# A change to a kernel

A Trainium2 kernel in Tile for eight cores. Each change is traced through the code before it is run; then its result is given, and at the end why.

## The inputs

From the reference program:

~~~python
kernel_name = 'mk_adaln_d1_jaxref_r8_ed65a6'
_drawn_inputs = setup_float32
def setup_float32(seed: int=0):
    np.random.seed(seed)
    _w = jnp.asarray
    def _L0_attn_setup():
        import jax, jax.numpy as jnp
        import numpy as np
        H = 512
        D = H // 4
        key = jax.random.key(0)
        k1, k2, k3, k4, k5 = jax.random.split(key, 5)
        x = jax.random.normal(k1, (4, 512, H), dtype=jnp.float32)
        s_in = 1.0 / np.sqrt(H)
        Wqkv = jax.random.normal(k2, (H, 3 * D), dtype=jnp.float32) * s_in
        bqkv = jax.random.normal(k3, (3 * D,), dtype=jnp.float32) * 0.01
        Wo = jax.random.normal(k4, (D, H), dtype=jnp.float32) * (1.0 / np.sqrt(D))
        bo = jax.random.normal(k5, (H,), dtype=jnp.float32) * 0.01
        return {'x': x, 'Wqkv': Wqkv, 'bqkv': bqkv, 'Wo': Wo, 'bo': bo}
    _L0_attn_in = _L0_attn_setup()
    def _L0_ffn_setup():
        import jax, jax.numpy as jnp
        import numpy as np
        NUM_EXPERTS = 4
        HIDDEN = 512
        RANK = 8
        ALPHA = 8.0
        SCALE = ALPHA / RANK
        key = jax.random.key(0)
        ks = jax.random.split(key, 6)
        B, T, H, E, R = (4, 512, HIDDEN, NUM_EXPERTS, RANK)
        x = jax.random.normal(ks[0], (B, T, H), dtype=jnp.float32)
        W_up = jax.random.normal(ks[1], (H, H), dtype=jnp.float32) / np.sqrt(H)
        gate_w = jax.random.normal(ks[2], (E, H), dtype=jnp.float32) / np.sqrt(H)
        expert_bias = jnp.zeros((E,), dtype=jnp.float32)
        lora_A = jax.random.normal(ks[3], (E, R, H), dtype=jnp.float32) / np.sqrt(H)
        lora_B = jax.random.normal(ks[4], (E, H, R), dtype=jnp.float32) * 0.01
        return {'x': x, 'W_up': W_up, 'gate_w': gate_w, 'expert_bias': expert_bias, 'lora_A': lora_A, 'lora_B': lora_B}
    _L0_ffn_in = _L0_ffn_setup()
    _L0_c = _w((lambda *s: np.random.randn(*s).astype(np.float32) * 0.05)(4, 512))
    _L0_wmod = _w((lambda *s: np.random.randn(*s).astype(np.float32) * 0.05)(512, 6 * 512) * 512 ** (-0.5))
    _d = {'L0_attn_x': _L0_attn_in['x'], 'L0_attn_Wqkv': _L0_attn_in['Wqkv'], 'L0_attn_bqkv': _L0_attn_in['bqkv'], 'L0_attn_Wo': _L0_attn_in['Wo'], 'L0_attn_bo': _L0_attn_in['bo'], 'L0_ffn_W_up': _L0_ffn_in['W_up'], 'L0_ffn_gate_w': _L0_ffn_in['gate_w'], 'L0_ffn_expert_bias': _L0_ffn_in['expert_bias'], 'L0_ffn_lora_A': _L0_ffn_in['lora_A'], 'L0_ffn_lora_B': _L0_ffn_in['lora_B'], 'L0_c': _L0_c, 'L0_wmod': _L0_wmod}
    _x0 = _d['L0_attn_x']
    _d['L0_attn_x'] = jax.random.normal(jax.random.fold_in(jax.random.key(0), 1), (4, 512, 512), dtype=_x0.dtype)
    del _x0
    return _d
def setup_float32(seed=0):
    import zlib
    import numpy as np
    out = dict(_drawn_inputs(seed))
    spreads = {'L0_ffn_expert_bias': (0.0, 0.8)}
    factors = {'L0_attn_Wqkv': 2.671,
     'L0_attn_bqkv': 8.0,
     'L0_attn_Wo': 2.689,
     'L0_attn_bo': 8.0,
     'L0_ffn_gate_w': 8.0,
     'L0_ffn_lora_A': 8.0,
     'L0_ffn_lora_B': 8.0}
    for name, (base, spread) in spreads.items():
        noise = np.random.default_rng([zlib.crc32(name.encode()), seed]).standard_normal(out[name].shape)
        drawn = base * np.exp(spread * noise) if base else spread * noise
        out[name] = jnp.asarray(drawn.astype(out[name].dtype))
    for name, factor in factors.items():
        out[name] = (out[name] * factor).astype(out[name].dtype)
    return out
def setup_inputs():
    return {k: jnp.asarray(v).astype(jnp.bfloat16) for k, v in setup_float32(0).items()}
~~~

## The kernel

This version passes the check below.

~~~python
import concourse.bass as bass
import concourse.tile as tile
from concourse import mybir
from concourse.masks import make_identity
from concourse.libnrt import (
    PhysicalAddress,
    get_dma_mask_from_physical,
    logical_to_physical_core_id,
)
BF = mybir.dt.bfloat16
HF = mybir.dt.float16
F32 = mybir.dt.float32
U32 = mybir.dt.uint32
AF = mybir.ActivationFunctionType
OP = mybir.AluOpType
AX = mybir.AxisListType
ET = mybir.EngineType
P = 128
H = 512
EPS = 1e-5
def input_shard_spec():
    b = ("core_a", "core_b")
    return {"L0_attn_x": (b, None, None), "L0_c": (b, None)}
def kernel(tc, ins, outs):
    nc = tc.nc
    ins = {k: v[:] for k, v in ins.items()}
    x = ins["L0_attn_x"][0]
    c = ins["L0_c"][0]
    wmod = ins["L0_wmod"]
    out = outs[0][:].flatten_outer_dims()
    with (
        tc.sbuf_pool(name="const", bufs=1) as cp,
        tc.sbuf_pool(name="work", bufs=2) as wp,
        tc.psum_pool(name="ptr", bufs=2) as ptr,
        tc.psum_pool(name="pmm", bufs=4) as pmm,
        tc.psum_pool(name="psm", bufs=1) as psm,
    ):
        stage = [cp.tile([P, 8, H], BF, name=f"stage{t}") for t in range(2)]
        with tc.collective(
            replica_groups=[list(range(8))], shared_outs=[s[:] for s in stage], sems=2
        ) as cc:
            body(tc, nc, ins, x, c, wmod, out, cp, wp, ptr, pmm, psm, stage, cc)
def body(tc, nc, ins, x, c, wmod, out, cp, wp, ptr, pmm, psm, stage, cc):
    half = nc.partition_id() % 2
    c_sb = cp.tile([P, 4], BF, name="c_sb")
    nc.sync.dma_start(out=c_sb[:], in_=c.rearrange("(p k) -> p k", k=4))
    x_sb = cp.tile([P, 4, H], BF, name="x_sb")
    for t in range(4):
        nc.sync.dma_start(out=x_sb[:, t, :], in_=x[t * P : (t + 1) * P, :])
    wm = []
    wv = wmod.rearrange("(p k) n -> p k n", k=4)
    for j in range(6):
        wm.append(cp.tile([P, 4, H], BF, name=f"wm{j}"))
    for j in (0, 1):
        nc.sync.dma_start(out=wm[j][:], in_=wv[:, :, j * H : (j + 1) * H])
    wqkv = cp.tile([P, 4, 384], BF, name="wqkv")
    nc.sync.dma_start(
        out=wqkv[:], in_=ins["L0_attn_Wqkv"].rearrange("(p k) n -> p k n", k=4)
    )
    bqkv = cp.tile([P, 3], BF, name="bqkv")
    nc.gpsimd.dma_start(
        out=bqkv[:], in_=ins["L0_attn_bqkv"].rearrange("(k p) -> p k", p=P)
    )
    wo = cp.tile([P, H], BF, name="wo")
    nc.sync.dma_start(out=wo[:], in_=ins["L0_attn_Wo"])
    nc.sync.dma_start(out=wm[2][:], in_=wv[:, :, 2 * H : 3 * H])
    wup = cp.tile([P, 4, H], BF, name="wup")
    nc.sync.dma_start(
        out=wup[:], in_=ins["L0_ffn_W_up"].rearrange("(p q) h -> p q h", q=4)
    )
    for j in (5, 3, 4):
        nc.sync.dma_start(out=wm[j][:], in_=wv[:, :, j * H : (j + 1) * H])
    ga36 = cp.tile([36, H], BF, name="ga36")
    nc.gpsimd.dma_start(
        out=ga36[0:32, :], in_=ins["L0_ffn_lora_A"].flatten_outer_dims()
    )
    nc.gpsimd.dma_start(out=ga36[32:36, :], in_=ins["L0_ffn_gate_w"])
    lb = cp.tile([P, 4, 4, 8], BF, name="lb")
    nc.gpsimd.dma_start(
        out=lb[:], in_=ins["L0_ffn_lora_B"].rearrange("e (p q) r -> p e q r", q=4)
    )
    bo_bc = cp.tile([P, H], BF, name="bo_bc")
    nc.gpsimd.dma_start(
        out=bo_bc[:],
        in_=ins["L0_attn_bo"].rearrange("(o c) -> o c", o=1).broadcast_to([P, H]),
    )
    eb_bc = cp.tile([P, 4], BF, name="eb_bc")
    nc.gpsimd.dma_start(
        out=eb_bc[:],
        in_=ins["L0_ffn_expert_bias"].rearrange("(o c) -> o c", o=1).broadcast_to([P, 4]),
    )
    xq = cp.tile([P, 2, H], BF, name="xq")
    nc.gpsimd.dma_start(
        out=xq[:],
        in_=x[bass.ds(half * 256, 256), :].rearrange("(t p) c -> p t c", p=P),
    )
    ident = cp.tile([P, P], HF, name="ident")
    make_identity(nc, ident[:])
    mhalf = cp.tile([P, 4], F32, name="mhalf")
    nc.gpsimd.memset(mhalf[:], -0.5)
    eidx = cp.tile([P, 4, 8], F32, name="eidx")
    for e in range(4):
        nc.gpsimd.memset(eidx[:, e, :], float(e))
    lg = [cp.tile([P, 8], F32, name=f"lg{t}") for t in range(2)]
    for t in range(2):
        nc.gpsimd.memset(lg[t][:], -3.0e38)
    sg = cp.tile([P, 4], F32, name="sg")
    nc.scalar.activation(sg[:], c_sb[:], AF.Exp, scale=-1.0)
    nc.vector.tensor_scalar_add(sg[:], sg[:], 1.0)
    nc.vector.reciprocal(sg[:], sg[:])
    sc = cp.tile([P, 4], HF, name="sc")
    nc.vector.tensor_mul(sc[:], sg[:], c_sb[:])
    xh = cp.tile([P, 4, H], HF, name="xh")
    mv = cp.tile([P, 4, 2], F32, name="mv")
    rs = cp.tile([P, 4], F32, name="rs")
    for t in range(4):
        st = wp.tile([P, 6], F32, name="st")
        nc.vector.bn_stats(st[:], x_sb[:, t, :])
        nc.vector.bn_aggr(mv[:, t, :], st[:])
        nc.gpsimd.tensor_scalar_add(rs[:, t : t + 1], mv[:, t, 1:2], EPS)
        nc.gpsimd.tensor_tensor(
            rs[:, t : t + 1], rs[:, t : t + 1], mhalf[:, 0:1], op=OP.pow
        )
        nc.vector.tensor_scalar(
            xh[:, t, :], x_sb[:, t, :], mv[:, t, 0:1], rs[:, t : t + 1],
            op0=OP.subtract, op1=OP.mult,
        )
    def mod_cols(j):
        ps = psm.tile([P, 4], F32, name="modps")
        wj = wm[j][:].rearrange("p k (n q) -> p k q n", q=4)
        for q in range(4):
            for k in range(4):
                nc.tensor.matmul(
                    ps[:, q : q + 1], wj[:, k, q, :], sc[:, k : k + 1],
                    start=(k == 0), stop=(k == 3),
                )
        return ps
    def clampg(ps, g):
        a = wp.tile([P, 4], F32, name="cla")
        b = wp.tile([P, 4], F32, name="clb")
        m = wp.tile([P, 4], F32, name="clm")
        nc.vector.tensor_copy(m[:], ps[:])
        nc.vector.scalar_tensor_tensor(
            a[:], m[:], -1.0, m[:], op0=OP.mult, op1=OP.max
        )
        nc.vector.tensor_scalar_max(a[:], a[:], 0.25)
        nc.vector.tensor_scalar(b[:], m[:], 0.0, 2.0, op0=OP.is_ge, op1=OP.mult)
        nc.vector.scalar_tensor_tensor(
            g[:], b[:], -1.0, a[:], op0=OP.add, op1=OP.mult
        )
    sa = cp.tile([P, 4], F32, name="sa")
    nc.vector.tensor_copy(sa[:], mod_cols(0)[:])
    ca = cp.tile([P, 4], F32, name="ca")
    nc.vector.tensor_scalar_add(ca[:], mod_cols(1)[:], 1.0)
    hT = cp.tile([P, 4, H], HF, name="hT")
    for q in range(4):
        tp = ptr.tile([P, H], HF, name="tp")
        for t in range(4):
            nc.tensor.transpose(
                tp[:, t * P : (t + 1) * P],
                xh[:, t, :].rearrange("p (n q) -> p q n", q=4)[:, q, :],
                ident[:],
            )
        if q % 2 == 0:
            nc.vector.tensor_scalar(
                hT[:, q, :], tp[:], ca[:, q : q + 1], sa[:, q : q + 1],
                op0=OP.mult, op1=OP.add,
            )
        else:
            nc.scalar.activation(
                hT[:, q, :], tp[:], AF.Identity,
                scale=ca[:, q : q + 1], bias=sa[:, q : q + 1],
            )
    def proj(lo):
        ps = pmm.tile([P, H], F32, name="mm")
        for k in range(4):
            nc.tensor.matmul(
                ps[:], wqkv[:, k, lo : lo + P], hT[:, k, :],
                start=(k == 0), stop=(k == 3),
            )
        return ps
    bq = cp.tile([P, 3], F32, name="bq")
    nc.vector.tensor_copy(bq[:], bqkv[:])
    kT = cp.tile([P, H], HF, name="kT")
    qT = cp.tile([P, 256], HF, name="qT")
    kps = proj(P)
    nc.scalar.activation(kT[:], kps[:], AF.Identity, bias=bq[:, 1:2])
    qps = proj(0)
    nc.vector.tensor_scalar_add(
        qT[:], qps[:, bass.ds(half * 256, 256)], bq[:, 0:1]
    )
    v = cp.tile([P, 4, P], HF, name="v")
    vps = pmm.tile([P, 4, P], F32, name="mm")
    for t in range(4):
        for k in range(4):
            nc.tensor.matmul(
                vps[:, t, :], hT[:, k, t * P : (t + 1) * P], wqkv[:, k, 256:384],
                start=(k == 0), stop=(k == 3),
            )
    nc.vector.tensor_copy(v[:], vps[:])
    gaf = cp.tile([P, 4], HF, name="gaf")
    clampg(mod_cols(2), gaf)
    ga_ps = pmm.tile([P, 4, P], F32, name="mm")
    for q in range(4):
        nc.tensor.matmul(
            ga_ps[:, q, :], gaf[:, q : q + 1].broadcast_to([P, P]), ident[:],
            start=True, stop=True,
        )
    ga_bc = cp.tile([P, H], F32, name="ga_bc")
    nc.scalar.copy(ga_bc[:].rearrange("p (n q) -> p q n", q=4), ga_ps[:])
    wog = cp.tile([P, H], HF, name="wog")
    nc.gpsimd.tensor_mul(wog[:], wo[:], ga_bc[:])
    xb = cp.tile([P, 2, H], F32, name="xb")
    bog = cp.tile([P, H], F32, name="bog")
    nc.gpsimd.tensor_mul(bog[:], bo_bc[:], ga_bc[:])
    for t in range(2):
        nc.gpsimd.tensor_add(xb[:, t, :], xq[:, t, :], bog[:])
    gbf = cp.tile([P, 4], F32, name="gbf")
    clampg(mod_cols(5), gbf)
    wupg = cp.tile([P, 4, H], HF, name="wupg")
    for q in range(4):
        nc.gpsimd.tensor_scalar_mul(wupg[:, q, :], wup[:, q, :], gbf[:, q : q + 1])
    wuT = cp.tile([P, 4, H], HF, name="wuT")
    for k in range(4):
        tp = ptr.tile([P, H], HF, name="tp")
        for q in range(4):
            nc.tensor.transpose(
                tp[:, q * P : (q + 1) * P],
                wupg[:, q, :].rearrange("p (n k) -> p k n", k=4)[:, k, :],
                ident[:],
            )
        nc.scalar.copy(wuT[:, k, :], tp[:])
    ga36h = cp.tile([36, H], HF, name="ga36h")
    nc.gpsimd.tensor_copy(ga36h[:], ga36[:])
    aT = cp.tile([P, 4, 36], HF, name="aT")
    tpa = ptr.tile([P, 4, 36], HF, name="tp")
    for k in range(4):
        nc.tensor.transpose(
            tpa[:, k, :],
            ga36h[:].rearrange("p (n k) -> p k n", k=4)[:, k, :],
            ident[0:36, 0:36],
        )
    nc.scalar.copy(aT[:], tpa[:])
    lbg = cp.tile([P, 4, 4, 8], HF, name="lbg")
    for q in range(4):
        nc.gpsimd.tensor_scalar_mul(lbg[:, q], lb[:, :, q, :], gbf[:, q : q + 1])
    bT = cp.tile([32, 4, P], HF, name="bT")
    tpb = ptr.tile([32, 4, P], HF, name="tp")
    for q in range(4):
        nc.tensor.transpose(
            tpb[:, q, :], lbg[:, q].rearrange("p e r -> p (e r)"), ident[:]
        )
    nc.scalar.copy(bT[:], tpb[:])
    sb = cp.tile([P, 4], F32, name="sb")
    nc.vector.tensor_copy(sb[:], mod_cols(3)[:])
    cb = cp.tile([P, 4], F32, name="cb")
    nc.vector.tensor_scalar_add(cb[:], mod_cols(4)[:], 1.0)
    scale = float(1.0 / (128.0**0.5))
    y = [cp.tile([P, H], BF, name=f"y{t}") for t in range(2)]
    for t in range(2):
        sps = pmm.tile([P, H], F32, name="mm")
        nc.tensor.matmul(
            sps[:], qT[:, t * P : (t + 1) * P], kT[:], start=True, stop=True
        )
        mx = wp.tile([P, 1], F32, name="mx")
        nc.vector.reduce_max(mx[:], sps[:], axis=AX.X)
        nmx = wp.tile([P, 1], F32, name="nmx")
        nc.vector.tensor_scalar_mul(nmx[:], mx[:], -scale)
        pr = wp.tile([P, H], HF, name="pr")
        zs = wp.tile([P, 1], F32, name="zs")
        nc.scalar.activation(
            pr[:], sps[:], AF.Exp, bias=nmx[:], scale=scale, accum_out=zs[:]
        )
        rz = wp.tile([P, 1], F32, name="rz")
        nc.vector.reciprocal(rz[:], zs[:])
        tp = ptr.tile([P, 4, P], HF, name="tp")
        for k in range(4):
            nc.tensor.transpose(tp[:, k, :], pr[:, k * P : (k + 1) * P], ident[:])
        pT = wp.tile([P, 4, P], HF, name="pT")
        nc.vector.tensor_copy(pT[:], tp[:])
        ops_ = pmm.tile([P, P], F32, name="mm")
        for k in range(4):
            nc.tensor.matmul(
                ops_[:], pT[:, k, :], v[:, k, :], start=(k == 0), stop=(k == 3)
            )
        o = wp.tile([P, P], HF, name="o")
        nc.vector.tensor_scalar_mul(o[:], ops_[:], rz[:])
        tpo = ptr.tile([P, P], HF, name="tp")
        nc.tensor.transpose(tpo[:], o[:], ident[:])
        oT = wp.tile([P, P], HF, name="oT")
        nc.scalar.activation(oT[:], tpo[:], AF.Identity, bias=bq[:, 2:3])
        aps = pmm.tile([P, H], F32, name="mm")
        nc.tensor.matmul(aps[:], oT[:], wog[:], start=True, stop=True)
        x1 = wp.tile([P, H], F32, name="x1")
        nc.vector.tensor_add(x1[:], aps[:], xb[:, t, :])
        st = wp.tile([P, 6], F32, name="st")
        nc.vector.bn_stats(st[:], x1[:])
        m2 = wp.tile([P, 2], F32, name="m2")
        nc.vector.bn_aggr(m2[:], st[:])
        r2 = wp.tile([P, 1], F32, name="r2")
        nc.gpsimd.tensor_scalar_add(r2[:], m2[:, 1:2], EPS)
        nc.gpsimd.tensor_tensor(r2[:], r2[:], mhalf[:, 0:1], op=OP.pow)
        xh2 = wp.tile([P, H], HF, name="xh2")
        nc.vector.tensor_scalar(
            xh2[:], x1[:], m2[:, 0:1], r2[:], op0=OP.subtract, op1=OP.mult
        )
        h2 = wp.tile([P, 4, P], HF, name="h2")
        tp2 = ptr.tile([P, 4, P], HF, name="tp")
        for k in range(4):
            nc.tensor.transpose(
                tp2[:, k, :],
                xh2[:].rearrange("p (n k) -> p k n", k=4)[:, k, :],
                ident[:],
            )
        for k in range(4):
            if k % 2 == 0:
                nc.vector.tensor_scalar(
                    h2[:, k, :], tp2[:, k, :], cb[:, k : k + 1], sb[:, k : k + 1],
                    op0=OP.mult, op1=OP.add,
                )
            else:
                nc.scalar.activation(
                    h2[:, k, :], tp2[:, k, :], AF.Identity,
                    scale=cb[:, k : k + 1], bias=sb[:, k : k + 1],
                )
        zp = psm.tile([P, 36], F32, name="zp")
        for k in range(4):
            nc.tensor.matmul(
                zp[:], h2[:, k, :], aT[:, k, :], start=(k == 0), stop=(k == 3)
            )
        fps = pmm.tile([P, H], F32, name="mm")
        for k in range(4):
            nc.tensor.matmul(
                fps[:], h2[:, k, :], wuT[:, k, :], start=(k == 0), stop=False
            )
        nc.vector.tensor_add(lg[t][:, 0:4], zp[:, 32:36], eb_bc[:])
        m8 = wp.tile([P, 8], F32, name="m8")
        i8 = wp.tile([P, 8], U32, name="i8")
        nc.vector.max(m8[:], lg[t][:])
        nc.vector.max_index(i8[:], m8[:], lg[t][:])
        fi = wp.tile([P, 1], F32, name="fi")
        nc.vector.tensor_copy(fi[:], i8[:, 0:1])
        zm = wp.tile([P, 32], HF, name="zm")
        nc.vector.scalar_tensor_tensor(
            zm[:], eidx[:].rearrange("p e r -> p (e r)"), fi[:], zp[:, 0:32],
            op0=OP.is_equal, op1=OP.mult,
        )
        tpz = ptr.tile([32, P], HF, name="tp")
        nc.tensor.transpose(tpz[:], zm[:], ident[:])
        zT = wp.tile([32, P], HF, name="zT")
        nc.vector.tensor_copy(zT[:], tpz[:])
        nc.tensor.matmul(
            fps[:], zT[:], bT[:].rearrange("p q n -> p (q n)"), start=False, stop=True
        )
        nc.vector.tensor_add(
            y[t][:].rearrange("p (n q) -> p q n", q=4),
            fps[:].rearrange("p (q n) -> p q n", q=4),
            x1[:].rearrange("p (n q) -> p q n", q=4),
        )
        gather(tc, nc, cc, t, y[t], stage[t], out)
def gather(tc, nc, cc, t, y, stage, out):
    def phys(arm, r):
        return logical_to_physical_core_id(
            arm.logical - arm.logical % 8 + r, arm.node_id_4
        )
    for arm in tc.SwitchCoreId([ET.Pool, ET.SP], n=512):
        rank = arm.logical % 8
        dst = phys(arm, 0)
        if rank:
            pa = PhysicalAddress.from_phys(dst, node_id=arm.node_id_4)
            cc.remote_dma(
                stage[:, rank, :],
                y[:],
                remote_sem=cc.sems[t],
                pid=pa.pnc,
                routing_id=pa.rid,
                dma_engine_mask=get_dma_mask_from_physical(phys(arm, rank), dst),
            )
        else:
            n = sum(
                get_dma_mask_from_physical(phys(arm, r), dst).bit_count()
                for r in range(1, 8)
            )
            if t == 0:
                cc.wait_entry_barrier(synchronizes=[stage[:]])
            cc.wait_inc(cc.sems[t], n, acquire=[stage[:]])
            nc.sync.dma_start(out=out[t * P : (t + 1) * P, :], in_=y[:])
            for r in range(1, 8):
                row = (r * 2 + t) * P
                nc.sync.dma_start(out=out[row : row + P, :], in_=stage[:, r, :])
~~~

## The check

Each version is built for the chip and then run in the instruction-level simulator with its race detector on. The run must end, and the outputs must be finite and agree with the reference within bounds. A version can fail by a data race, a semaphore race, a deadlock, NaN or inf, wrong values, a read of memory that it has not written, or a refusal by the build. The simulator fills memory that was never written with NaN and refuses most reads of bytes that still belong to an earlier tile. Tile gives a tile its slot at its first write; tiles of one tag take their slots in the order in which the code first writes them, while other ready work may be reordered; a deadlock over slots is found when the kernel is built. The race detector takes semaphore waits and drains, with what follows from them, as order. Queue order serves between TensorE's matmuls and transposes, except in the row-tile case below; on another engine it does not order a compute instruction's write after an earlier compute instruction's read, whatever the distance. It also counts as data races, when nothing orders them, two engines on one PSUM bank and 32-partition quadrant, reads included; two matmuls from different row tiles of one tiling mode into one bank and quadrant; and two Pool instructions in which different Q7 cores both read or both write the same 16 partitions, the cores being counted from each operand's start partition. A wait on an engine's compute instruction covers its earlier compute instructions. Most reads of SBUF or PSUM bytes last written under another tensor's name are refused, padding included.

## Change 1, to the kernel above

~~~diff
--- before.py
+++ after.py
@@ -18,373 +18,423 @@
 P = 128
 H = 512
 EPS = 1e-5
+ZS = 1.0 / 32.0
 def input_shard_spec():
     b = ("core_a", "core_b")
-    return {"L0_attn_x": (b, None, None), "L0_c": (b, None)}
+    return {
+        "L0_attn_x": (b, None, None),
+        "L0_wmod": (None, ("core_a", "core_b", "hbm")),
+    }
 def kernel(tc, ins, outs):
     nc = tc.nc
     ins = {k: v[:] for k, v in ins.items()}
-    x = ins["L0_attn_x"][0]
-    c = ins["L0_c"][0]
-    wmod = ins["L0_wmod"]
     out = outs[0][:].flatten_outer_dims()
     with (
         tc.sbuf_pool(name="const", bufs=1) as cp,
         tc.sbuf_pool(name="work", bufs=2) as wp,
-        tc.psum_pool(name="ptr", bufs=2) as ptr,
-        tc.psum_pool(name="pmm", bufs=4) as pmm,
-        tc.psum_pool(name="psm", bufs=1) as psm,
+        tc.psum_pool(name="pmm", bufs=8) as pp,
     ):
-        stage = [cp.tile([P, 8, H], BF, name=f"stage{t}") for t in range(2)]
+        stage = [
+            [cp.tile([P, H], BF, name=f"st{t}_{r}") for r in range(1, 8)]
+            for t in range(2)
+        ]
+        every = cp.tile([4, 8, 384], HF, name="every")
+        shared = [every[:]] + [s[:] for row in stage for s in row]
         with tc.collective(
-            replica_groups=[list(range(8))], shared_outs=[s[:] for s in stage], sems=2
+            replica_groups=[list(range(8))], shared_outs=shared, sems=15
         ) as cc:
-            body(tc, nc, ins, x, c, wmod, out, cp, wp, ptr, pmm, psm, stage, cc)
-def body(tc, nc, ins, x, c, wmod, out, cp, wp, ptr, pmm, psm, stage, cc):
-    half = nc.partition_id() % 2
-    c_sb = cp.tile([P, 4], BF, name="c_sb")
-    nc.sync.dma_start(out=c_sb[:], in_=c.rearrange("(p k) -> p k", k=4))
-    x_sb = cp.tile([P, 4, H], BF, name="x_sb")
-    for t in range(4):
-        nc.sync.dma_start(out=x_sb[:, t, :], in_=x[t * P : (t + 1) * P, :])
-    wm = []
-    wv = wmod.rearrange("(p k) n -> p k n", k=4)
-    for j in range(6):
-        wm.append(cp.tile([P, 4, H], BF, name=f"wm{j}"))
-    for j in (0, 1):
-        nc.sync.dma_start(out=wm[j][:], in_=wv[:, :, j * H : (j + 1) * H])
-    wqkv = cp.tile([P, 4, 384], BF, name="wqkv")
-    nc.sync.dma_start(
-        out=wqkv[:], in_=ins["L0_attn_Wqkv"].rearrange("(p k) n -> p k n", k=4)
-    )
-    bqkv = cp.tile([P, 3], BF, name="bqkv")
-    nc.gpsimd.dma_start(
-        out=bqkv[:], in_=ins["L0_attn_bqkv"].rearrange("(k p) -> p k", p=P)
-    )
-    wo = cp.tile([P, H], BF, name="wo")
-    nc.sync.dma_start(out=wo[:], in_=ins["L0_attn_Wo"])
-    nc.sync.dma_start(out=wm[2][:], in_=wv[:, :, 2 * H : 3 * H])
-    wup = cp.tile([P, 4, H], BF, name="wup")
-    nc.sync.dma_start(
-        out=wup[:], in_=ins["L0_ffn_W_up"].rearrange("(p q) h -> p q h", q=4)
-    )
-    for j in (5, 3, 4):
-        nc.sync.dma_start(out=wm[j][:], in_=wv[:, :, j * H : (j + 1) * H])
-    ga36 = cp.tile([36, H], BF, name="ga36")
-    nc.gpsimd.dma_start(
-        out=ga36[0:32, :], in_=ins["L0_ffn_lora_A"].flatten_outer_dims()
-    )
-    nc.gpsimd.dma_start(out=ga36[32:36, :], in_=ins["L0_ffn_gate_w"])
-    lb = cp.tile([P, 4, 4, 8], BF, name="lb")
-    nc.gpsimd.dma_start(
-        out=lb[:], in_=ins["L0_ffn_lora_B"].rearrange("e (p q) r -> p e q r", q=4)
-    )
-    bo_bc = cp.tile([P, H], BF, name="bo_bc")
-    nc.gpsimd.dma_start(
-        out=bo_bc[:],
-        in_=ins["L0_attn_bo"].rearrange("(o c) -> o c", o=1).broadcast_to([P, H]),
-    )
-    eb_bc = cp.tile([P, 4], BF, name="eb_bc")
-    nc.gpsimd.dma_start(
-        out=eb_bc[:],
-        in_=ins["L0_ffn_expert_bias"].rearrange("(o c) -> o c", o=1).broadcast_to([P, 4]),
-    )
-    xq = cp.tile([P, 2, H], BF, name="xq")
-    nc.gpsimd.dma_start(
-        out=xq[:],
-        in_=x[bass.ds(half * 256, 256), :].rearrange("(t p) c -> p t c", p=P),
-    )
+            with tc.manual_schedule():
+                body(tc, nc, ins, out, cp, wp, pp, every, stage, cc)
+def body(tc, nc, ins, out, cp, wp, pp, every, stage, cc):
+    pid = nc.partition_id()
+    V, S, G, T, D = nc.vector, nc.scalar, nc.gpsimd, nc.tensor, nc.sync
+    def ps(name, shape=(P, H), dt=F32):
+        return pp.tile(list(shape), dt, name="mm")
+    warm = cp.tile([P, H], HF, name="warm")
+    V.memset(warm[:], 0.0)
+    ones = cp.tile([P, P], HF, name="ones")
+    V.memset(ones[:], 1.0)
     ident = cp.tile([P, P], HF, name="ident")
     make_identity(nc, ident[:])
-    mhalf = cp.tile([P, 4], F32, name="mhalf")
-    nc.gpsimd.memset(mhalf[:], -0.5)
     eidx = cp.tile([P, 4, 8], F32, name="eidx")
     for e in range(4):
-        nc.gpsimd.memset(eidx[:, e, :], float(e))
-    lg = [cp.tile([P, 8], F32, name=f"lg{t}") for t in range(2)]
-    for t in range(2):
-        nc.gpsimd.memset(lg[t][:], -3.0e38)
-    sg = cp.tile([P, 4], F32, name="sg")
-    nc.scalar.activation(sg[:], c_sb[:], AF.Exp, scale=-1.0)
-    nc.vector.tensor_scalar_add(sg[:], sg[:], 1.0)
-    nc.vector.reciprocal(sg[:], sg[:])
-    sc = cp.tile([P, 4], HF, name="sc")
-    nc.vector.tensor_mul(sc[:], sg[:], c_sb[:])
+        V.memset(eidx[:, e, :], float(e))
+    row40 = cp.tile([1, 40], BF, name="row40")
+    V.memset(row40[:], 0.0)
+    V.memset(row40[:, 36:40], -3.0e38)
+    def dummy(n):
+        w = ps("warmps")
+        for _ in range(n):
+            T.matmul(w[:], warm[:, 0:P], warm[:], start=True, stop=True)
+    c_sb = cp.tile([P, 4, 4], BF, name="c_sb")
+    D.dma_start(out=c_sb[:], in_=ins["L0_c"].rearrange("b (p k) -> p b k", k=4))
+    wm = cp.tile([P, 4, 384], BF, name="wm")
+    D.dma_start(out=wm[:], in_=ins["L0_wmod"].rearrange("(p k) n -> p k n", k=4))
+    x_sb = cp.tile([P, 4, H], BF, name="x_sb")
+    x = ins["L0_attn_x"][0]
+    half = pid % 2
+    oth = (pid + 1) % 2
+    for t in range(4):
+        base = (half if t < 2 else oth) * 256 + (t % 2) * P
+        D.dma_start(out=x_sb[:, t, :], in_=x[bass.ds(base, P), :])
+    wqkv = cp.tile([P, 4, 384], BF, name="wqkv")
+    D.dma_start(
+        out=wqkv[:], in_=ins["L0_attn_Wqkv"].rearrange("(p k) n -> p k n", k=4)
+    )
+    bq3 = cp.tile([3, P], BF, name="bq3")
+    D.dma_start(out=bq3[:], in_=ins["L0_attn_bqkv"].rearrange("(k p) -> k p", p=P))
+    wo = cp.tile([P, H], BF, name="wo")
+    D.dma_start(out=wo[:], in_=ins["L0_attn_Wo"])
+    bo4 = cp.tile([4, H], BF, name="bo4")
+    D.dma_start(
+        out=bo4[:],
+        in_=ins["L0_attn_bo"].rearrange("(o c) -> o c", o=1).broadcast_to([4, H]),
+    )
+    wup = cp.tile([P, 4, H], BF, name="wup")
+    D.dma_start(out=wup[:], in_=ins["L0_ffn_W_up"].rearrange("(p q) h -> p q h", q=4))
+    ga36 = cp.tile([36, H], BF, name="ga36")
+    D.dma_start(out=ga36[0:32, :], in_=ins["L0_ffn_lora_A"].flatten_outer_dims())
+    D.dma_start(out=ga36[32:36, :], in_=ins["L0_ffn_gate_w"])
+    lb = cp.tile([P, 4, 4, 8], BF, name="lb")
+    D.dma_start(
+        out=lb[:], in_=ins["L0_ffn_lora_B"].rearrange("e (p q) r -> p e q r", q=4)
+    )
+    D.dma_start(
+        out=row40[:, 32:36], in_=ins["L0_ffn_expert_bias"].rearrange("(o c) -> o c", o=1)
+    )
+    dummy(6)
+    sg = cp.tile([P, 4, 4], F32, name="sg")
+    S.activation(sg[:], c_sb[:], AF.Exp, scale=-1.0)
+    V.tensor_scalar_add(sg[:], sg[:], 1.0)
+    V.reciprocal(sg[:], sg[:])
+    sc = cp.tile([P, 4, 4], HF, name="sc")
+    V.tensor_mul(sc[:], sg[:], c_sb[:])
+    mps = ps("mps", (4, 384))
+    for k in range(4):
+        T.matmul(mps[:], sc[:, :, k], wm[:, k, :], start=(k == 0), stop=(k == 3))
+    mine = cp.tile([4, 384], HF, name="mine")
+    S.copy(mine[:], mps[:])
+    n = cc.remote_dma_broadcast_einops(
+        every[:], mine[:], remote_sem=cc.sems[0], repeat="R p f -> S p R f"
+    )
+    dummy(4)
     xh = cp.tile([P, 4, H], HF, name="xh")
+    xT = cp.tile([P, 4, H], HF, name="xT")
     mv = cp.tile([P, 4, 2], F32, name="mv")
     rs = cp.tile([P, 4], F32, name="rs")
-    for t in range(4):
-        st = wp.tile([P, 6], F32, name="st")
-        nc.vector.bn_stats(st[:], x_sb[:, t, :])
-        nc.vector.bn_aggr(mv[:, t, :], st[:])
-        nc.gpsimd.tensor_scalar_add(rs[:, t : t + 1], mv[:, t, 1:2], EPS)
-        nc.gpsimd.tensor_tensor(
-            rs[:, t : t + 1], rs[:, t : t + 1], mhalf[:, 0:1], op=OP.pow
-        )
-        nc.vector.tensor_scalar(
-            xh[:, t, :], x_sb[:, t, :], mv[:, t, 0:1], rs[:, t : t + 1],
-            op0=OP.subtract, op1=OP.mult,
-        )
-    def mod_cols(j):
-        ps = psm.tile([P, 4], F32, name="modps")
-        wj = wm[j][:].rearrange("p k (n q) -> p k q n", q=4)
+    nm = cp.tile([P, 4], F32, name="nm")
+    def ln_stats(t):
+        st = wp.tile([P, 6], F32, name="st1")
+        V.bn_stats(st[:], x_sb[:, t, :])
+        V.bn_aggr(mv[:, t, :], st[:])
+        V.tensor_scalar(
+            rs[:, t : t + 1], mv[:, t, 1:2], EPS, -0.5, op0=OP.add, op1=OP.pow
+        )
+    def ln_norm(t):
+        if t < 3:
+            V.scalar_tensor_tensor(
+                nm[:, t : t + 1], mv[:, t, 0:1], -1.0, rs[:, t : t + 1],
+                op0=OP.mult, op1=OP.mult,
+            )
+            S.activation(
+                xh[:, t, :], x_sb[:, t, :], AF.Identity,
+                scale=rs[:, t : t + 1], bias=nm[:, t : t + 1],
+            )
+        else:
+            V.tensor_scalar(
+                xh[:, t, :], x_sb[:, t, :], mv[:, t, 0:1], rs[:, t : t + 1],
+                op0=OP.subtract, op1=OP.mult,
+            )
+    def ln_tr(t):
+        tp = ps("tp", (P, 4, P), HF)
         for q in range(4):
-            for k in range(4):
-                nc.tensor.matmul(
-                    ps[:, q : q + 1], wj[:, k, q, :], sc[:, k : k + 1],
-                    start=(k == 0), stop=(k == 3),
-                )
-        return ps
-    def clampg(ps, g):
-        a = wp.tile([P, 4], F32, name="cla")
-        b = wp.tile([P, 4], F32, name="clb")
-        m = wp.tile([P, 4], F32, name="clm")
-        nc.vector.tensor_copy(m[:], ps[:])
-        nc.vector.scalar_tensor_tensor(
-            a[:], m[:], -1.0, m[:], op0=OP.mult, op1=OP.max
-        )
-        nc.vector.tensor_scalar_max(a[:], a[:], 0.25)
-        nc.vector.tensor_scalar(b[:], m[:], 0.0, 2.0, op0=OP.is_ge, op1=OP.mult)
-        nc.vector.scalar_tensor_tensor(
-            g[:], b[:], -1.0, a[:], op0=OP.add, op1=OP.mult
-        )
-    sa = cp.tile([P, 4], F32, name="sa")
-    nc.vector.tensor_copy(sa[:], mod_cols(0)[:])
-    ca = cp.tile([P, 4], F32, name="ca")
-    nc.vector.tensor_scalar_add(ca[:], mod_cols(1)[:], 1.0)
-    hT = cp.tile([P, 4, H], HF, name="hT")
-    for q in range(4):
-        tp = ptr.tile([P, H], HF, name="tp")
-        for t in range(4):
-            nc.tensor.transpose(
-                tp[:, t * P : (t + 1) * P],
+            T.transpose(
+                tp[:, q, :],
                 xh[:, t, :].rearrange("p (n q) -> p q n", q=4)[:, q, :],
                 ident[:],
             )
-        if q % 2 == 0:
-            nc.vector.tensor_scalar(
-                hT[:, q, :], tp[:], ca[:, q : q + 1], sa[:, q : q + 1],
-                op0=OP.mult, op1=OP.add,
-            )
+        o = xT[:, :, t * P : (t + 1) * P]
+        if t % 2 == 0:
+            S.copy(o, tp[:])
         else:
-            nc.scalar.activation(
-                hT[:, q, :], tp[:], AF.Identity,
-                scale=ca[:, q : q + 1], bias=sa[:, q : q + 1],
-            )
-    def proj(lo):
-        ps = pmm.tile([P, H], F32, name="mm")
-        for k in range(4):
-            nc.tensor.matmul(
-                ps[:], wqkv[:, k, lo : lo + P], hT[:, k, :],
+            V.tensor_copy(o, tp[:])
+    for t in range(4):
+        ln_stats(t)
+        ln_norm(t)
+    for t in range(4):
+        ln_tr(t)
+    eb1 = cp.tile([4, 1], HF, name="eb1")
+    V.tensor_copy(eb1[:], ident[0:4, bass.ds(pid // 2, 1)])
+    eb2 = cp.tile([4, 1], HF, name="eb2")
+    V.tensor_scalar_mul(eb2[:], eb1[:], 2.0)
+    cc.wait_inc(cc.sems[0], n, acquire=[every[:]])
+    ev = every[:].rearrange("b r f -> b (r f)")
+    mp = ps("mp", (P, 6, 4))
+    def mod_cols(j):
+        w = ev[:, j * H : (j + 1) * H].rearrange("b (n q) -> b q n", q=4)
+        for q in range(4):
+            T.matmul(mp[:, j, q : q + 1], w[:, q, :], eb1[:], start=True, stop=True)
+    mod_cols(1)
+    mod_cols(0)
+    ca1 = cp.tile([P, 4], F32, name="ca1")
+    V.tensor_scalar_add(ca1[:], mp[:, 1, :], 1.0)
+    sa16 = cp.tile([P, 4], HF, name="sa16")
+    V.tensor_copy(sa16[:], mp[:, 0, :])
+    for j in (5, 4, 3):
+        mod_cols(j)
+    wq = cp.tile([P, 4, 384], HF, name="wq")
+    for k in range(4):
+        if k % 2 == 0:
+            V.tensor_scalar_mul(wq[:, k, :], wqkv[:, k, :], ca1[:, k : k + 1])
+        else:
+            S.activation(wq[:, k, :], wqkv[:, k, :], AF.Copy, scale=ca1[:, k : k + 1])
+    bps = ps("bps", (P, 3))
+    T.matmul(bps[:], bq3[:], ident[0:3, 0:3], start=True, stop=False)
+    for j in range(3):
+        for k in range(4):
+            T.matmul(
+                bps[:, j : j + 1], wqkv[:, k, j * P : (j + 1) * P], sa16[:, k : k + 1],
+                start=False, stop=(j == 2 and k == 3),
+            )
+    bq = cp.tile([P, 2], F32, name="bq")
+    V.tensor_copy(bq[:], bps[:, 0:2])
+    bv = cp.tile([P, 1], HF, name="bv")
+    V.tensor_copy(bv[:], bps[:, 2:3])
+    kps = ps("kps")
+    for k in range(4):
+        T.matmul(kps[:], wq[:, k, P : 2 * P], xT[:, k, :], start=(k == 0), stop=(k == 3))
+    qps = ps("qps", (P, 256))
+    for k in range(4):
+        T.matmul(qps[:], wq[:, k, 0:P], xT[:, k, 0:256], start=(k == 0), stop=(k == 3))
+    kT = cp.tile([P, H], HF, name="kT")
+    S.activation(kT[:], kps[:], AF.Identity, bias=bq[:, 1:2])
+    qT = cp.tile([P, 256], HF, name="qT")
+    V.tensor_scalar(
+        qT[:], qps[:], bq[:, 0:1], float(1.0 / (128.0**0.5)), op0=OP.add, op1=OP.mult
+    )
+    vps = ps("vps", (P, 4, P))
+    for t in range(4):
+        for k in range(4):
+            T.matmul(
+                vps[:, t, :], xT[:, k, t * P : (t + 1) * P], wq[:, k, 256:384],
                 start=(k == 0), stop=(k == 3),
             )
-        return ps
-    bq = cp.tile([P, 3], F32, name="bq")
-    nc.vector.tensor_copy(bq[:], bqkv[:])
-    kT = cp.tile([P, H], HF, name="kT")
-    qT = cp.tile([P, 256], HF, name="qT")
-    kps = proj(P)
-    nc.scalar.activation(kT[:], kps[:], AF.Identity, bias=bq[:, 1:2])
-    qps = proj(0)
-    nc.vector.tensor_scalar_add(
-        qT[:], qps[:, bass.ds(half * 256, 256)], bq[:, 0:1]
-    )
     v = cp.tile([P, 4, P], HF, name="v")
-    vps = pmm.tile([P, 4, P], F32, name="mm")
-    for t in range(4):
-        for k in range(4):
-            nc.tensor.matmul(
-                vps[:, t, :], hT[:, k, t * P : (t + 1) * P], wqkv[:, k, 256:384],
-                start=(k == 0), stop=(k == 3),
-            )
-    nc.vector.tensor_copy(v[:], vps[:])
-    gaf = cp.tile([P, 4], HF, name="gaf")
-    clampg(mod_cols(2), gaf)
-    ga_ps = pmm.tile([P, 4, P], F32, name="mm")
+    tt = [dict() for _ in range(2)]
+    def att_scores(t):
+        d = tt[t]
+        d["s"] = ps("s")
+        T.matmul(d["s"][:], qT[:, t * P : (t + 1) * P], kT[:], start=True, stop=True)
+        d["nmx"] = wp.tile([P, 1], F32, name="nmx")
+        V.tensor_reduce(d["nmx"][:], d["s"][:], axis=AX.X, op=OP.max, negate=True)
+        d["pr"] = wp.tile([P, H], HF, name="pr")
+        d["zs"] = wp.tile([P, 1], F32, name="zs")
+        S.activation(
+            d["pr"][:], d["s"][:], AF.Exp, bias=d["nmx"][:], accum_out=d["zs"][:]
+        )
+    att_scores(0)
+    S.copy(v[:], vps[:])
+    s1 = cp.tile([4, H], HF, name="s1")
+    g1 = cp.tile([4, H], HF, name="g1")
+    gar = cp.tile([4, H], HF, name="gar")
+    gav = ev[:, 2 * H : 3 * H]
+    V.tensor_scalar(s1[:], gav, 0.0, 0.5, op0=OP.is_ge, op1=OP.subtract)
+    V.scalar_tensor_tensor(g1[:], s1[:], 2.0, gav, op0=OP.mult, op1=OP.mult)
+    V.scalar_tensor_tensor(gar[:], g1[:], 0.25, s1[:], op0=OP.max, op1=OP.mult)
+    gaps = ps("gaps")
+    T.matmul(gaps[:], eb2[:].broadcast_to([4, P]), gar[:], start=True, stop=True)
+    wog = cp.tile([P, H], HF, name="wog")
+    V.tensor_mul(wog[:], wo[:], gaps[:])
+    bog4 = cp.tile([4, H], HF, name="bog4")
+    V.tensor_mul(bog4[:], gar[:], bo4[:])
+    att_scores(1)
+    rcps = ps("rcps")
+    T.matmul(rcps[:], bv[:].broadcast_to([P, P]), wog[:], start=True, stop=False)
+    T.matmul(rcps[:], eb2[:].broadcast_to([4, P]), bog4[:], start=False, stop=True)
+    rc = cp.tile([P, H], HF, name="rc")
+    S.copy(rc[:], rcps[:])
+    gbm = cp.tile([P, 4], F32, name="gbm")
+    gbs = cp.tile([P, 4], F32, name="gbs")
+    V.tensor_copy(gbm[:], mp[:, 5, :])
+    V.tensor_scalar(gbs[:], gbm[:], 0.0, 0.5, op0=OP.is_ge, op1=OP.subtract)
+    V.scalar_tensor_tensor(gbm[:], gbs[:], 2.0, gbm[:], op0=OP.mult, op1=OP.mult)
+    V.scalar_tensor_tensor(gbm[:], gbm[:], 0.25, gbs[:], op0=OP.max, op1=OP.mult)
+    cb1 = cp.tile([P, 4], F32, name="cb1")
+    V.tensor_scalar_add(cb1[:], mp[:, 4, :], 1.0)
+    sb = cp.tile([P, 4], F32, name="sb")
+    V.tensor_copy(sb[:], mp[:, 3, :])
+    dgb = cp.tile([P, 4, P], HF, name="dgb")
     for q in range(4):
-        nc.tensor.matmul(
-            ga_ps[:, q, :], gaf[:, q : q + 1].broadcast_to([P, P]), ident[:],
-            start=True, stop=True,
-        )
-    ga_bc = cp.tile([P, H], F32, name="ga_bc")
-    nc.scalar.copy(ga_bc[:].rearrange("p (n q) -> p q n", q=4), ga_ps[:])
-    wog = cp.tile([P, H], HF, name="wog")
-    nc.gpsimd.tensor_mul(wog[:], wo[:], ga_bc[:])
-    xb = cp.tile([P, 2, H], F32, name="xb")
-    bog = cp.tile([P, H], F32, name="bog")
-    nc.gpsimd.tensor_mul(bog[:], bo_bc[:], ga_bc[:])
-    for t in range(2):
-        nc.gpsimd.tensor_add(xb[:, t, :], xq[:, t, :], bog[:])
-    gbf = cp.tile([P, 4], F32, name="gbf")
-    clampg(mod_cols(5), gbf)
-    wupg = cp.tile([P, 4, H], HF, name="wupg")
-    for q in range(4):
-        nc.gpsimd.tensor_scalar_mul(wupg[:, q, :], wup[:, q, :], gbf[:, q : q + 1])
+        G.tensor_scalar(
+            dgb[:, q, :], ident[:], gbm[:, q : q + 1], 2.0, op0=OP.mult, op1=OP.mult
+        )
     wuT = cp.tile([P, 4, H], HF, name="wuT")
-    for k in range(4):
-        tp = ptr.tile([P, H], HF, name="tp")
+    aT = cp.tile([P, 4, 36], HF, name="aT")
+    bT = cp.tile([32, H], HF, name="bT")
+    def w_aT():
+        a = ps("a", (P, 4, 36))
+        for k in range(4):
+            T.matmul(
+                a[:, k, :], ga36[:].rearrange("p (n k) -> p k n", k=4)[:, k, :],
+                ident[0:36, 0:36], start=True, stop=True,
+            )
+        S.copy(aT[:], a[:])
+    def w_bT():
+        b = ps("b", (32, 4, P))
         for q in range(4):
-            nc.tensor.transpose(
-                tp[:, q * P : (q + 1) * P],
-                wupg[:, q, :].rearrange("p (n k) -> p k n", k=4)[:, k, :],
-                ident[:],
-            )
-        nc.scalar.copy(wuT[:, k, :], tp[:])
-    ga36h = cp.tile([36, H], HF, name="ga36h")
-    nc.gpsimd.tensor_copy(ga36h[:], ga36[:])
-    aT = cp.tile([P, 4, 36], HF, name="aT")
-    tpa = ptr.tile([P, 4, 36], HF, name="tp")
-    for k in range(4):
-        nc.tensor.transpose(
-            tpa[:, k, :],
-            ga36h[:].rearrange("p (n k) -> p k n", k=4)[:, k, :],
-            ident[0:36, 0:36],
-        )
-    nc.scalar.copy(aT[:], tpa[:])
-    lbg = cp.tile([P, 4, 4, 8], HF, name="lbg")
-    for q in range(4):
-        nc.gpsimd.tensor_scalar_mul(lbg[:, q], lb[:, :, q, :], gbf[:, q : q + 1])
-    bT = cp.tile([32, 4, P], HF, name="bT")
-    tpb = ptr.tile([32, 4, P], HF, name="tp")
-    for q in range(4):
-        nc.tensor.transpose(
-            tpb[:, q, :], lbg[:, q].rearrange("p e r -> p (e r)"), ident[:]
-        )
-    nc.scalar.copy(bT[:], tpb[:])
-    sb = cp.tile([P, 4], F32, name="sb")
-    nc.vector.tensor_copy(sb[:], mod_cols(3)[:])
-    cb = cp.tile([P, 4], F32, name="cb")
-    nc.vector.tensor_scalar_add(cb[:], mod_cols(4)[:], 1.0)
-    scale = float(1.0 / (128.0**0.5))
-    y = [cp.tile([P, H], BF, name=f"y{t}") for t in range(2)]
-    for t in range(2):
-        sps = pmm.tile([P, H], F32, name="mm")
-        nc.tensor.matmul(
-            sps[:], qT[:, t * P : (t + 1) * P], kT[:], start=True, stop=True
-        )
-        mx = wp.tile([P, 1], F32, name="mx")
-        nc.vector.reduce_max(mx[:], sps[:], axis=AX.X)
-        nmx = wp.tile([P, 1], F32, name="nmx")
-        nc.vector.tensor_scalar_mul(nmx[:], mx[:], -scale)
-        pr = wp.tile([P, H], HF, name="pr")
-        zs = wp.tile([P, 1], F32, name="zs")
-        nc.scalar.activation(
-            pr[:], sps[:], AF.Exp, bias=nmx[:], scale=scale, accum_out=zs[:]
-        )
-        rz = wp.tile([P, 1], F32, name="rz")
-        nc.vector.reciprocal(rz[:], zs[:])
-        tp = ptr.tile([P, 4, P], HF, name="tp")
-        for k in range(4):
-            nc.tensor.transpose(tp[:, k, :], pr[:, k * P : (k + 1) * P], ident[:])
+            T.matmul(b[:, q, :], lb[:, :, q, :], dgb[:, q, :], start=True, stop=True)
+        S.copy(bT[:].rearrange("p (n q) -> p q n", q=4), b[:])
+    def w_up(k):
+        w = ps("w", (P, 4, P))
+        for q in range(4):
+            T.matmul(
+                w[:, q, :],
+                wup[:, q, :].rearrange("p (n k) -> p k n", k=4)[:, k, :],
+                dgb[:, q, :], start=True, stop=True,
+            )
+        S.copy(wuT[:, k, :].rearrange("p (n q) -> p q n", q=4), w[:])
+    def att_mid(t):
+        d = tt[t]
+        z = wp.tile([P, 4], F32, name="z")
+        d["z"] = z
+        z16 = wp.tile([P, 1], HF, name="z16")
+        V.tensor_scalar_mul(z16[:], d["zs"][:], ZS)
+        V.tensor_copy(z[:, 0:1], z16[:])
+        V.reciprocal(z[:, 1:2], z[:, 0:1])
+        V.scalar_tensor_tensor(
+            z[:, 2:3], z[:, 0:1], EPS, z[:, 0:1], op0=OP.mult, op1=OP.mult
+        )
+        d["dz"] = wp.tile([P, P], HF, name="dz")
+        G.tensor_scalar_mul(d["dz"][:], ident[:], z[:, 0:1])
+        d["dy"] = wp.tile([P, P], HF, name="dy")
+        G.tensor_scalar_mul(d["dy"][:], ident[:], z[:, 1:2])
+        tp = ps("tp", (P, 4, P), HF)
+        for k in range(4):
+            T.transpose(tp[:, k, :], d["pr"][:, k * P : (k + 1) * P], ident[:])
         pT = wp.tile([P, 4, P], HF, name="pT")
-        nc.vector.tensor_copy(pT[:], tp[:])
-        ops_ = pmm.tile([P, P], F32, name="mm")
-        for k in range(4):
-            nc.tensor.matmul(
-                ops_[:], pT[:, k, :], v[:, k, :], start=(k == 0), stop=(k == 3)
-            )
-        o = wp.tile([P, P], HF, name="o")
-        nc.vector.tensor_scalar_mul(o[:], ops_[:], rz[:])
-        tpo = ptr.tile([P, P], HF, name="tp")
-        nc.tensor.transpose(tpo[:], o[:], ident[:])
+        V.tensor_copy(pT[:], tp[:])
+        ops_ = ps("o", (P, P))
+        for k in range(4):
+            T.matmul(ops_[:], v[:, k, :], pT[:, k, :], start=(k == 0), stop=(k == 3))
         oT = wp.tile([P, P], HF, name="oT")
-        nc.scalar.activation(oT[:], tpo[:], AF.Identity, bias=bq[:, 2:3])
-        aps = pmm.tile([P, H], F32, name="mm")
-        nc.tensor.matmul(aps[:], oT[:], wog[:], start=True, stop=True)
-        x1 = wp.tile([P, H], F32, name="x1")
-        nc.vector.tensor_add(x1[:], aps[:], xb[:, t, :])
-        st = wp.tile([P, 6], F32, name="st")
-        nc.vector.bn_stats(st[:], x1[:])
+        S.activation(oT[:], ops_[:], AF.Copy, scale=ZS)
+        a = ps("a")
+        T.matmul(a[:], d["dz"][:], x_sb[:, t, :], start=True, stop=False)
+        T.matmul(a[:], d["dz"][:], rc[:], start=False, stop=False)
+        T.matmul(a[:], oT[:], wog[:], start=False, stop=True)
+        d["a"] = a
+    def ln2(t):
+        d = tt[t]
+        z = d["z"]
+        a = d["a"]
+        st = wp.tile([P, 6], F32, name="st2")
+        V.bn_stats(st[:], a[:])
+        xc = wp.tile([P, H], HF, name="xc")
+        d["xc"] = xc
+        S.copy(xc[:], a[:])
         m2 = wp.tile([P, 2], F32, name="m2")
-        nc.vector.bn_aggr(m2[:], st[:])
+        V.bn_aggr(m2[:], st[:])
         r2 = wp.tile([P, 1], F32, name="r2")
-        nc.gpsimd.tensor_scalar_add(r2[:], m2[:, 1:2], EPS)
-        nc.gpsimd.tensor_tensor(r2[:], r2[:], mhalf[:, 0:1], op=OP.pow)
-        xh2 = wp.tile([P, H], HF, name="xh2")
-        nc.vector.tensor_scalar(
-            xh2[:], x1[:], m2[:, 0:1], r2[:], op0=OP.subtract, op1=OP.mult
-        )
+        V.tensor_scalar(
+            r2[:], m2[:, 1:2], z[:, 2:3], -0.5, op0=OP.add, op1=OP.pow
+        )
+        dr = wp.tile([P, P], HF, name="dr")
+        V.tensor_scalar_mul(dr[:], ident[:], r2[:])
+        dm = wp.tile([P, P], HF, name="dm")
+        V.scalar_tensor_tensor(
+            dm[:], dr[:], m2[:, 0:1], ones[:], op0=OP.mult, op1=OP.mult
+        )
+        d["f"] = ps("f")
+        h = ps("h", (P, 4, P))
+        xk = xc[:].rearrange("p (n k) -> p k n", k=4)
+        for k in range(4):
+            T.matmul(h[:, k, :], xk[:, k, :], dr[:], start=True, stop=False)
+            T.matmul(h[:, k, :], mones[:], dm[:], start=False, stop=True)
         h2 = wp.tile([P, 4, P], HF, name="h2")
-        tp2 = ptr.tile([P, 4, P], HF, name="tp")
-        for k in range(4):
-            nc.tensor.transpose(
-                tp2[:, k, :],
-                xh2[:].rearrange("p (n k) -> p k n", k=4)[:, k, :],
-                ident[:],
-            )
+        d["h2"] = h2
         for k in range(4):
             if k % 2 == 0:
-                nc.vector.tensor_scalar(
-                    h2[:, k, :], tp2[:, k, :], cb[:, k : k + 1], sb[:, k : k + 1],
+                V.tensor_scalar(
+                    h2[:, k, :], h[:, k, :], cb1[:, k : k + 1], sb[:, k : k + 1],
                     op0=OP.mult, op1=OP.add,
                 )
             else:
-                nc.scalar.activation(
-                    h2[:, k, :], tp2[:, k, :], AF.Identity,
-                    scale=cb[:, k : k + 1], bias=sb[:, k : k + 1],
+                S.activation(
+                    h2[:, k, :], h[:, k, :], AF.Identity,
+                    scale=cb1[:, k : k + 1], bias=sb[:, k : k + 1],
                 )
-        zp = psm.tile([P, 36], F32, name="zp")
-        for k in range(4):
-            nc.tensor.matmul(
-                zp[:], h2[:, k, :], aT[:, k, :], start=(k == 0), stop=(k == 3)
-            )
-        fps = pmm.tile([P, H], F32, name="mm")
-        for k in range(4):
-            nc.tensor.matmul(
-                fps[:], h2[:, k, :], wuT[:, k, :], start=(k == 0), stop=False
-            )
-        nc.vector.tensor_add(lg[t][:, 0:4], zp[:, 32:36], eb_bc[:])
+    def ffn(t):
+        d = tt[t]
+        h2 = d["h2"]
+        f = d["f"]
+        zp = ps("zp", (P, 40))
+        T.matmul(zp[:], ones[0:1, :], row40[:], start=True, stop=False)
+        for k in range(4):
+            T.matmul(
+                zp[:, 0:36], h2[:, k, :], aT[:, k, :], start=False, stop=(k == 3)
+            )
+        T.matmul(f[:], d["dy"][:], d["xc"][:], start=True, stop=False)
+        for k in range(4):
+            T.matmul(f[:], h2[:, k, :], wuT[:, k, :], start=False, stop=False)
         m8 = wp.tile([P, 8], F32, name="m8")
         i8 = wp.tile([P, 8], U32, name="i8")
-        nc.vector.max(m8[:], lg[t][:])
-        nc.vector.max_index(i8[:], m8[:], lg[t][:])
+        V.max(m8[:], zp[:, 32:40])
+        V.max_index(i8[:], m8[:], zp[:, 32:40])
         fi = wp.tile([P, 1], F32, name="fi")
-        nc.vector.tensor_copy(fi[:], i8[:, 0:1])
+        V.tensor_copy(fi[:], i8[:, 0:1])
         zm = wp.tile([P, 32], HF, name="zm")
-        nc.vector.scalar_tensor_tensor(
+        V.scalar_tensor_tensor(
             zm[:], eidx[:].rearrange("p e r -> p (e r)"), fi[:], zp[:, 0:32],
             op0=OP.is_equal, op1=OP.mult,
         )
-        tpz = ptr.tile([32, P], HF, name="tp")
-        nc.tensor.transpose(tpz[:], zm[:], ident[:])
+        tpz = ps("tpz", (32, P), HF)
+        T.transpose(tpz[:], zm[:], ident[:])
         zT = wp.tile([32, P], HF, name="zT")
-        nc.vector.tensor_copy(zT[:], tpz[:])
-        nc.tensor.matmul(
-            fps[:], zT[:], bT[:].rearrange("p q n -> p (q n)"), start=False, stop=True
-        )
-        nc.vector.tensor_add(
-            y[t][:].rearrange("p (n q) -> p q n", q=4),
-            fps[:].rearrange("p (q n) -> p q n", q=4),
-            x1[:].rearrange("p (n q) -> p q n", q=4),
-        )
-        gather(tc, nc, cc, t, y[t], stage[t], out)
+        V.tensor_copy(zT[:], tpz[:])
+        T.matmul(f[:], zT[:], bT[:], start=False, stop=True)
+        y = wp.tile([P, H], BF, name="y")
+        V.tensor_copy(y[:, 0:256], f[:, 0:256])
+        S.copy(y[:, 256:512], f[:, 256:512])
+        gather(tc, nc, cc, t, y, stage[t], out)
+    mones = cp.tile([P, P], HF, name="mones")
+    V.memset(mones[:], -1.0)
+    w_aT()
+    att_mid(0)
+    w_up(0)
+    w_up(1)
+    ln2(0)
+    att_mid(1)
+    w_up(2)
+    w_up(3)
+    w_bT()
+    ffn(0)
+    ln2(1)
+    ffn(1)
 def gather(tc, nc, cc, t, y, stage, out):
     def phys(arm, r):
         return logical_to_physical_core_id(
             arm.logical - arm.logical % 8 + r, arm.node_id_4
         )
+    sems = cc.sems[1 + 7 * t : 8 + 7 * t]
     for arm in tc.SwitchCoreId([ET.Pool, ET.SP], n=512):
         rank = arm.logical % 8
         dst = phys(arm, 0)
         if rank:
             pa = PhysicalAddress.from_phys(dst, node_id=arm.node_id_4)
             cc.remote_dma(
-                stage[:, rank, :],
+                stage[rank - 1][:],
                 y[:],
-                remote_sem=cc.sems[t],
+                remote_sem=sems[rank - 1],
                 pid=pa.pnc,
                 routing_id=pa.rid,
                 dma_engine_mask=get_dma_mask_from_physical(phys(arm, rank), dst),
             )
         else:
-            n = sum(
-                get_dma_mask_from_physical(phys(arm, r), dst).bit_count()
-                for r in range(1, 8)
-            )
+            nc.sync.dma_start(out=out[t * P : (t + 1) * P, :], in_=y[:])
             if t == 0:
-                cc.wait_entry_barrier(synchronizes=[stage[:]])
-            cc.wait_inc(cc.sems[t], n, acquire=[stage[:]])
-            nc.sync.dma_start(out=out[t * P : (t + 1) * P, :], in_=y[:])
+                cc.wait_entry_barrier(synchronizes=[stage[0][:]])
             for r in range(1, 8):
+                n = get_dma_mask_from_physical(phys(arm, r), dst).bit_count()
+                cc.wait_inc(sems[r - 1], n, acquire=[stage[r - 1][:]])
                 row = (r * 2 + t) * P
-                nc.sync.dma_start(out=out[row : row + P, :], in_=stage[:, r, :])
+                nc.sync.dma_start(out=out[row : row + P, :], in_=stage[r - 1][:])
~~~

### Trace

1. Hunks in diff order.
 - Shard spec: `L0_c` is whole (4x512); `L0_wmod` is cut to 3072/8 = 384 columns per core.
 - Pools: one PSUM tag `mm`, 8 slots. `stage` becomes 2x7 tiles, with a new shared `every` [4,8,384] and 15 semaphores. The body runs under `tc.manual_schedule()`.
 - Front: memsets, loads, `dummy`, own modulation slice, broadcast on `sems[0]`.
 - LN1 and QKV: modulation folded into `wq` and `bps`.
 - Attention: scores pre-scaled, softmax unnormalised with `z`; gates built from `gar` and `gbm`.
 - LN2 through matrices `dr`, `dm`; residual through `dy`; `zp` is 40 wide with `row40`.
 - Gather: one semaphore per (t, rank).

2. Modulation exchange. `mps` [4,384] sums k=0..3 of `sc[:, :, k]` against `wm[:, k, :]`: rows are batches, columns this core's 384. The f16 copy `mine` goes to row r of `every`; `ev` flattens (r f) to 3072, so chunk j is `j * H`. The helper's body is not printed; its returned `n` is what `cc.wait_inc(cc.sems[0], n, acquire=[every[:]])` uses. `sems[0]` has no other use: gather takes 1..7 for t=0 and 8..14 for t=1, which fits 15.

3. Batch selection. `eb1` is column `pid // 2` of `ident[0:4]`, that is 0..3 for pid 0..7, consistent with x being cut in four while `half` = pid % 2. `mod_cols(j)` with K=4 gives partition n, column q = value at 4n+q, the split `wqkv`'s "(p k)" uses. Each column is one `start=True` matmul. The next start clears bits over the bank, not data, as the Trainium skill's PSUM page states, so earlier columns survive. Column 2 of `mp` is unwritten; the readers take 0, 1, 3, 4, 5 only.

4. Do V's reads of `mp` (`ca1`, `sa16`) collide with TensorE writing chunks 5, 4, 3 in that bank? They share one tensor, and Tile serialises same-bank pairs of two engines within a tensor. The same rule covers `bn_stats` and `S.copy` on `a`, the V/S split of `h`, and the two halves of `f` into `y`.

5. PSUM slots in first-write order: warm, mps, warm, tp x4, mp, bps, kps, qps, vps, s, gaps, s, rcps, a, tp, o, a, w, w, h, tp, o, a, w, w, b, zp, f, tpz, h, zp, f, tpz. `ps("f")` is called in `ln2` before `h`, but f's first write is in `ffn`, after zp. Long holders include `mp` (until `sb`) and `vps` (past score 0). At score 0 mp, vps and s can coexist; in `ffn(0)`, a(1), f and one of zp or tpz make three. In code order this stays below 8. If slots merely rotated, rcps would meet mp's slot; mp's last readers are V copies that need nothing from rcps, so no runtime cycle closes.

6. Work tags have two slots. `z`, `xc`, `h2`, `pr`, `dz`, `dy`, `y` get exactly two tiles each. `st1` gets four, each consumed by `bn_aggr` in the same trip. `mones` is assigned and memset before `ln2(0)` is called.

7. QKV. `bps`: a start matmul from `bq3` (K=3) writes all 3 columns, then 12 matmuls accumulate. K=3 against K=128 is not two row tiles of one mode. `x_sb` puts own rows at t=0,1, so `xT[:, k, 0:256]` is the query half; keys and values share the permutation, which softmax ignores. qT carries the 128^-0.5, so `nmx` needs no scale.

8. Unnormalised residual. z = zs/32 rounded through f16, dz = diag(z), oT = o/32. So a = z(x + rc + attn@wog), with rc = bv@wog + gate*bo. Variance scales by z², and `z[:, 2:3]` is EPS*z², so `r2` is the rstd over z. h = x*r - m*r through `dr` and `dm` against -1. `dy` = diag(1/z) restores x1 in f. zs lies in about [1, 512], z in [0.03, 16]: safe in f16.

9. Gates. s1 = ±0.5, 2*s1*g = |g|, max with 0.25 times s1 gives half the clamp, and `eb2` = 2 or the 2.0 in `dgb` restores it. Gate values near 0.001 keep their sign in f16, apart from magnitudes near 3e-8.

10. Layout. `wuT` and `bT` are written through "p (n q) -> p q n", so f is in natural order like xc, and y needs no rearrangement. LoRA and gate rows use the same (n k) split as h2.

11. Routing. `zp` starts with K=1 over 40 columns, bias in 32..35 and -3e38 in 36..39, which bf16 holds. The later matmuls add to 0..35. `V.max` and `max_index` read eight written columns. K=1 then K=128 resembles the K=128 then K=32 mixing of `fps`.

12. Legality. Every Pool compute operand (`ident`, `gbm`, `dgb`, `dz`, `dy`, `z`) is in SBUF and starts at partition 0. Each V instruction has at most one PSUM tensor: `wo` with `gaps`, `eidx` with `zp`. Transposes write f16 from f16. All input loads are bf16 to bf16, so SP need not cast. Is the three-dimensional stationary `lb[:, :, q, :]` accepted? It names 32 columns for 32 output partitions; no printed line refuses it. Nor does the Trainium skill say that VectorE lacks `pow`.

13. Gather. Each wait has its own semaphore with one sender and its mask's bit count, then the store of that tile follows. The entry wait names only `stage[0]`, one of the seven tiles; the earlier version likewise named one of two stages, and each tile's own `acquire` orders its read. No peer needs rank 0 after the broadcast, so there is no cycle among cores.

14. Weighing: no fault is certain. The riskiest new access is the read of `every` after the broadcast, closed by the `wait_inc` with `acquire=[every[:]]`; the helper's inside is unprinted. The next risks are the three-dimensional stationary operand and slot handling under manual order. The forecast is a pass.

Verdict before the run: it passes the check (chance of passing: 69 in 100).

### Result

The version was refused by the build.

~~~text
AssertionError: matmul: the stationary operand (lhsT) lowers to [[128, 128], [32, 4], [1, 8]], which must be a [K, M] pattern with exactly one free dimension (got 3 dims including the partition dim); slice or rearrange lhsT so its free dims merge (the compiler back end: "RHS AP can only have one free dimension")
~~~

## Why change 1 failed

Another version passed the same check. Against the failing version (the hunks that bear on the fault; 4 others are left out):

~~~diff
--- before.py
+++ after.py
@@ -102,6 +105,7 @@
     D.dma_start(
         out=row40[:, 32:36], in_=ins["L0_ffn_expert_bias"].rearrange("(o c) -> o c", o=1)
     )
+    lbq = cp.tile([P, 4, 4, 8], BF, name="lbq")
     dummy(6)
     sg = cp.tile([P, 4, 4], F32, name="sg")
     S.activation(sg[:], c_sb[:], AF.Exp, scale=-1.0)
@@ -263,6 +270,7 @@
     V.tensor_scalar_add(cb1[:], mp[:, 4, :], 1.0)
     sb = cp.tile([P, 4], F32, name="sb")
     V.tensor_copy(sb[:], mp[:, 3, :])
+    G.tensor_copy(lbq[:].rearrange("p q e r -> p e q r"), lb[:])
     dgb = cp.tile([P, 4, P], HF, name="dgb")
     for q in range(4):
         G.tensor_scalar(
@@ -282,7 +290,7 @@
     def w_bT():
         b = ps("b", (32, 4, P))
         for q in range(4):
-            T.matmul(b[:, q, :], lb[:, :, q, :], dgb[:, q, :], start=True, stop=True)
+            T.matmul(b[:, q, :], lbq[:, q].rearrange("p e r -> p (e r)"), dgb[:, q, :], start=True, stop=True)
         S.copy(bT[:].rearrange("p (n q) -> p q n", q=4), b[:])
     def w_up(k):
         w = ps("w", (P, 4, P))
~~~

`w_bT` passes `lb[:, :, q, :]` as the stationary operand of `T.matmul`. `lb` is `[P, 4, 4, 8]` in the order partition, e, q, r, so one partition row is 128 elements. Fixing q leaves e with step 4 × 8 = 32 and count 4, and r with step 1 and count 8. That is the printed `[[128, 128], [32, 4], [1, 8]]`. The two free dims would merge only if the e step equalled the r run of 8. It is 32, so two remain where one is allowed, and the assertion stops the build. The rule comes from the message.

The repair adds `lbq`, filled by `G.tensor_copy(lbq[:].rearrange("p q e r -> p e q r"), lb[:])`. In `lbq[:, q]` e has step 8 and r step 1, so `rearrange("p e r -> p (e r)")` gives `[1, 32]`. This cures the operand and does not merely silence the check: the same values reach the matmul in the same e, r order.

The earlier passing kernel read `lb[:, :, q, :]` too, but on Pool, in `nc.gpsimd.tensor_scalar_mul(lbg[:, q], lb[:, :, q, :], ...)`. TensorE saw only the packed `lbg[:, q]`.

On a chip. The build refuses this version, so no program exists and nothing reaches a chip.

The trace in hindsight. Step 12 failed. It asked whether "the three-dimensional stationary `lb[:, :, q, :]`" is accepted and closed with "It names 32 columns for 32 output partitions; no printed line refuses it." It counted elements, left the steps 32 and 1 uncomputed, and closed on the absence of a rule. Step 14 kept the operand only as a "next risk".

The code held a signal. The other stationary operands of the changed version keep one free dim: `sc[:, :, k]` with step 4, `xk[:, k, :]` with step 4, `eb2[:].broadcast_to([4, P])` with step 0. The removed code packed the same data, scaled by `gbf`, into `lbg` and merged it with "p e r -> p (e r)" before TensorE took it.

Step 12 also left VectorE `pow` open. The message does not name it and the hunks shown do not touch it, so nothing printed here settles whether the build would refuse it there.

To carry over. When a change hands a sliced multi-dimensional tile straight to a matmul as lhsT, write out each free dim's step and count. Outside the DoubleRow modes they must merge into one, so there a slice that fixes an axis of size above 1 stored between two kept free axes of size above 1 cannot go in as it is; a packed copy first is one cure.
